# A change to a kernel

A Trainium2 kernel in raw Bass. Each change is traced through the code before it is run; then its result is given, and at the end why.

## The inputs

From the reference program:

~~~python
kernel_name = 'mk_adj_resnorm_d2_adj_r2_a765ba'
_drawn_inputs = setup_inputs
def setup_inputs(seed: int=0):
    np.random.seed(seed)
    _w = jnp.asarray
    def _rec_inputs():
        import jax
        import jax.numpy as jnp
        _gk = jax.random.key(seed)
        x = -0.0005207 + 1.001 * jax.random.normal(jax.random.fold_in(_gk, 1), (2048, 256), jnp.float32)
        _w = (1.0 + jnp.arange(2048, dtype=jnp.float32)) ** (-0.5)
        _w = _w / _w.mean()
        _pij = jnp.clip(0.00195312 * _w[:, None] * _w[None, :], 0.0, 1.0)
        _a = jax.random.uniform(jax.random.fold_in(_gk, 2), (2048, 2048)) < _pij
        adj = _a.astype(jnp.int32)
        return (x, adj)
    x, adj = _rec_inputs()
    def _L0_gnn_setup():
        import jax, jax.numpy as jnp
        import numpy as np
        HEAD_SIZE = 8
        QK_DIM = 256
        V_DIM = 256
        N = 2048
        ATT_DIM = QK_DIM // HEAD_SIZE
        SCALE = ATT_DIM ** (-0.5)
        NEG_FILL = jnp.float32(-9000000000000000.0)
        key = jax.random.key(seed)
        k1, k2, k3, k4 = jax.random.split(key, 4)
        x1 = jax.random.normal(k1, (N, QK_DIM), dtype=jnp.float32)
        x2 = jax.random.normal(k2, (N, QK_DIM), dtype=jnp.float32)
        v = jax.random.normal(k3, (N, V_DIM), dtype=jnp.float32)
        adj = jax.random.randint(k4, (N, N), 0, 2, dtype=jnp.int32)
        return {'x1': x1, 'x2': x2, 'v': v, 'adj': adj}
    _L0_gnn_all = _L0_gnn_setup()
    _L0_gnn_in = {k: v for k, v in _L0_gnn_all.items() if k in ('x2', 'v')}
    del _L0_gnn_all
    def _L1_gnn_setup():
        import jax, jax.numpy as jnp
        import numpy as np
        B, IN_F, OUT_F, H = (1024, 256, 256, 8)
        D = OUT_F // H
        key = jax.random.key(seed)
        ks = jax.random.split(key, 4)
        x = jax.random.normal(ks[0], (B, IN_F), dtype=jnp.float32)
        W_w = jax.random.normal(ks[1], (OUT_F, IN_F), dtype=jnp.float32) * (1.0 / np.sqrt(IN_F))
        W_b = jnp.zeros((OUT_F,), dtype=jnp.float32)
        a = jax.random.normal(ks[2], (2 * D, 1), dtype=jnp.float32) * 0.1
        adj = jax.random.randint(ks[3], (B, B), 0, 2, dtype=jnp.int32)
        return {'x': x, 'adj': adj, 'W_w': W_w, 'W_b': W_b, 'a': a}
    _L1_gnn_all = _L1_gnn_setup()
    _L1_gnn_in = {k: v for k, v in _L1_gnn_all.items() if k in ('W_w', 'W_b', 'a')}
    del _L1_gnn_all
    return {'x': x, 'adj': adj, 'L0_gnn_x2': _L0_gnn_in['x2'], 'L0_gnn_v': _L0_gnn_in['v'], 'L1_gnn_W_w': _L1_gnn_in['W_w'], 'L1_gnn_W_b': _L1_gnn_in['W_b'], 'L1_gnn_a': _L1_gnn_in['a']}
def setup_inputs(seed=0):
    import zlib
    import numpy as np
    out = dict(_drawn_inputs(seed))
    spreads = {'L1_gnn_W_b': (0.0, 0.1)}
    factors = {}
    for name, (base, spread) in spreads.items():
        noise = np.random.default_rng([zlib.crc32(name.encode()), seed]).standard_normal(out[name].shape)
        drawn = base * np.exp(spread * noise) if base else spread * noise
        out[name] = jnp.asarray(drawn.astype(out[name].dtype))
    for name, factor in factors.items():
        out[name] = (out[name] * factor).astype(out[name].dtype)
    return out
~~~

## The kernel

This version passes the check below. Parts that the changes do not touch are left out, as marked.

~~~python
from contextlib import ExitStack
import concourse.bass as bass
from concourse import mybir
F32 = mybir.dt.float32
BF16 = mybir.dt.bfloat16
I32 = mybir.dt.int32
I16 = mybir.dt.int16
ALU = mybir.AluOpType
ACT = mybir.ActivationFunctionType
AX_X = mybir.AxisListType.X
ts = bass.ts
P = 128
H = 8
SLOPE = 0.2
EPS = 1e-5
NEG0 = 9000000000000000.0
NEG1 = 1000000000.0
STEPS = (1 + 3 * H + 5, 1 + 5 * H + 8)
ELU_AT = 1 + 5 * H + 1
BIG = 2.0 ** 100
TINY = 1e-30
TOP = 8
RUN = 16
RING = (24, 44)
TURNED = 24
WEIGHTED = (3, 10)
PLACES_AHEAD = 64
SLOTS = (2048, 1024, 760, 648, 559, 508, 469, 450, 425, 405, 373, 358, 344, 333, 325, 315)
SEGS = (16,) + (8,) * 2 + (4,) * 7 + (2,) * 6
BIG_TILE = 0
BIG_CHUNKS = SLOTS[BIG_TILE] // P
GROUPS = ((1,), (0,), (10, 11, 12, 13), (7, 8, 9), (4, 5, 6), (2, 3), (14, 15))
KEEP = (24, 0, 16, 16, 24, 24, 16)
BIG_GROUP = 1
SECOND = (0, 1, 2, 3, 4, 5, 6)
REACH = (32, 128, 32, 32, 32, 32, 32)
RUN_ON = 10
LAND_ON = 4
TURN_ON = 7
AHEAD = 1.5
FORESIGHT = 0.1
V_FIRST = 15
LATER = {"rows": 20.0, ("weigh", 0): 20.0, ("sums", 0): 2.0, ("fill", 0): 2.0, "flags": -20.0, "evac": 5.0, ("diagonal", 0): 5.0,
         "norm": 5.0, "shift": -1.0, ("gather", 0): -1.0, "queries": -0.5, "turn_pens": -20.0, "emit": 5.0, "refine": 5.0, "mean_v": 5.0,
         "move_big": -20.0, "move": 5.0}
def paired(g):
    return all(SEGS[t] == 2 for t in GROUPS[g])
def sorted_by(g):
    return sum(i != BIG_GROUP and not paired(i) for i in range(g + 1))
class Steps:
    def __init__(self, eng, sem, base=0):
        self.eng, self.sem, self.base, self.n = eng, sem, base, 0
    def did(self, ins):
        ins.then_inc(self.sem, 1)
        self.n += 1
    def wait(self, but=0):
        if self.base + self.n - but > 0:
            self.eng.wait_ge(self.sem, self.base + self.n - but)
# ... lines 59 to 61 left out
        self.k0, self.q0, self.C, self.start, self.c_first, self.c_end = [], [], [], {}, {}, {}
# ... lines 63 to 134 left out
    def reporting(self, b):
        return b + self.reports[b:].index(True)
    def reports_by(self, b):
        return sum(self.reports[:self.reporting(b) + 1])
    def weighed_into(self, b):
        n0 = self.batch0[1, 0]
        return b % WEIGHTED[0] if b < n0 else (b - n0) % WEIGHTED[1]
    def place_before(self, b):
        return max([i for i in range(b) if self.weighed_into(i) == self.weighed_into(b)], default=None)
    def behind(self, q, by=RUN_ON):
        return sum(self.qs[1][i] + self.C[g] + by <= q for i, g in enumerate(SECOND))
    def stored(self, layer, q):
        i = [i for i, q0 in enumerate(self.qs[layer]) if q0 <= q][-1]
        return self.q0[self.groups[layer][i]] + q - self.qs[layer][i]
    def tile_of(self, layer, k):
        return self.order.index(self.order_of[layer][k])
    def turn_of_k(self, layer, k):
        return [i for i, k0 in enumerate(self.ks[layer]) if k0 <= k][-1]
    def last_chunk(self, layer, k):
        i = self.turn_of_k(layer, k)
        t = self.order_of[layer][k]
        return self.qs[layer][i] + self.c_end[t] - 1
    def pieces_by(self, g):
        return sum(len(self.pieces[i]) for i in range(g + 1))
    def group_of_k(self, k):
        return [g for g in range(len(GROUPS)) if self.k0[g] <= k][-1]
    def group_of_q(self, q):
        return [g for g in range(len(GROUPS)) if self.q0[g] <= q][-1]
    def sel_first(self, t):
        return [u for u, (q, k, _, _) in enumerate(self.sels[0]) if self.order[k] == t][0]
    def found_by(self, q):
        g = self.group_of_q(q)
        if g == BIG_GROUP:
            return g + (q - self.q0[g]) // 4 + 1
        return g + 1 + (3 if g > BIG_GROUP else 0)
    def ended_in(self, layer, turn, i):
        c0, m = self.batches[layer, turn][i]
        g = self.groups[layer][turn]
        return [self.ks[layer][turn] + j for j, t in enumerate(GROUPS[g]) if c0 < self.c_end[t] <= c0 + m]
class Order:
    def __init__(self):
        self.stages, self.last = {}, {}
    def put(self, engine, time, rank, stage, *after, lag=0.08, holds=None, frees=None):
        after = {a for a in after if a}
        rank += LATER.get(stage[:2], LATER.get(stage[0], 0.0))
        if stage[0] in self.last:
            after.add(self.last[stage[0]])
        self.last[stage[0]] = stage
        self.stages[stage] = (engine, time, rank, after, lag, holds, frees)
    def chains(self, followers):
        open_ends = {stage: len(followers.get(stage, [])) for stage in self.stages}
        done = [stage for stage, n in open_ends.items() if n == 0]
        chain = {}
        for stage in done:
            engine, time, _, after, lag, _, _ = self.stages[stage]
            chain[stage] = time + max((chain[f] + (0.0 if self.stages[f][0] == engine else lag) for f in followers.get(stage, [])), default=0.0)
            for a in after:
                open_ends[a] -= 1
                if open_ends[a] == 0:
                    done.append(a)
        return chain
    def flat(self):
        followers, missing, ready = {}, {}, {}
        for stage, (_, _, _, after, _, _, _) in self.stages.items():
# ... lines 199 to 210 left out
        def earliest(stage):
            holds = self.stages[stage][5]
            return max(ready[stage], free[holds]) if holds else ready[stage]
# ... lines 214 to 233 left out
def all_stages(plan):
    NG, NK, NQ = len(GROUPS), len(plan.order), plan.n_chunks
    o = Order()
    put = o.put
    parts_of = [4 if SEGS[t] > 4 else 2 for t in plan.order]
    where = [(layer, g, i) for layer in range(2) for g in range(NG) for i in range(len(plan.batches[layer, g]))]
    def last_rows(k):
        return ("rows", k, parts_of[k] - 1, parts_of[k])
    def piece(i):
        return [p for g in range(NG) for p in plan.pieces[g] if p[1] == i][0]
    def listed(q):
        g = plan.group_of_q(q)
        return ("find_big", (q - plan.q0[g]) // 4 * 4 + 3) if g == BIG_GROUP else ("find", g)
    def turned(layer, q):
        if layer:
            return ("choose", plan.sel_of[1][q][-1])
        u = plan.sel_of[0][q][-1]
        return [("copy_edges", a, m) for g in range(NG) for a, m in plan.quads[g] if a <= u < a + m][0]
    def last_pens(name, g):
        return (name, g, len(plan.pen_turns[g]) - 1)
    def scored(b):
        _, g, i = where[b]
        return ("score", 0, g, i // 2 * 2)
    def last_sums(layer, k):
        return ("sums",) + [w for w in where if w[0] == layer and k in plan.ended_in(*w)][0]
    def list_stages(g):
        n, k0, rank = len(GROUPS[g]), plan.k0[g], g - AHEAD
# ... lines 261 to 289 left out
    def gather_stages(layer, turn):
        for q in range(plan.qs[layer][turn], plan.qs[layer][turn] + plan.C[plan.groups[layer][turn]]):
            after = [("weigh",) + where[plan.batch_of[layer, q - RING[layer]]]] if q >= RING[layer] else []
            if layer == 0:
                after += [listed(q), ("mean_v", 3) if q >= V_FIRST else None]
            else:
                after += [("store", NK - 1), ("weigh",) + where[len(where) // 2 - 1], ("back", 1, plan.behind(q) - 1) if plan.behind(q) else None,
                          ("turn", 1, plan.behind(q, TURN_ON) - 1) if plan.behind(q, TURN_ON) else None]
            put("POOL", 1.25, 100 * layer + turn, ("gather", layer, q), *after, lag=2.0 if layer else 3.1)
    def edge_stages(layer, turn):
        g = plan.groups[layer][turn]
        n, rank = layer * NG + turn, 100 * layer + turn
# ... lines 302 to 339 left out
    def tile_stages(layer, k, rank):
# ... lines 341 to 351 left out
            put("SP", 0.5, rank - 2, ("store", k), ("evac", k), lag=2.2)
            g = plan.group_of_k(k)
            if k == plan.k0[g] + len(GROUPS[g]) - 1:
                put("POOL", 0.7, rank - 0.3, ("spread", g), ("evac", k))
        else:
            put("DVE", 0.7, rank - 0.2, ("norm_a", k), end, ("emit", k - 4) if k >= 4 else ("normed", NK - 4 + k))
            put("ACT", 0.9, rank - 0.3, ("elu", k), ("norm_a", k), ("norm_b", k - 2) if k >= 2 else None)
            put("DVE", 0.95, rank - 0.2, ("norm_b", k), ("elu", k))
            put("ACT", 1.0, rank - 0.3, ("spread_of_b", k), ("norm_b", k))
            if k % 2:
                put("ACT", 0.5, rank - 0.3, ("guess", k // 2), ("spread_of_b", k))
                put("DVE", 0.8, rank - 0.3, ("refine", k // 2), ("guess", k // 2))
            put("ACT", 0.6, rank - 0.3, ("emit", k), ("refine", k // 2), ("out", k - 2) if k >= 2 else None)
            put("SP", 0.5, rank - 2, ("out", k), ("emit", k), lag=2.2)
    put("SP", 0.0, 0.0, ("v",), lag=18.0)
    put("SP", 6.0, 0.5, ("w",), lag=14.0)
    put("PE", 2.2, 0.0, ("sum_w",), ("w",), ("copy_mean", 0))
    put("ACT", 0.7, 0.0, ("copy_w",), ("sum_w",))
    put("POOL", 5.8, 0.0, ("split_b",), ("copy_w",))
# ... lines 371 to 398 left out
def ends_layer(k):
    return k >= len(SLOTS) - len(GROUPS[-1])
def bank_of(n):
    return 1 if n >= len(GROUPS) - 1 and (n - len(GROUPS) + 1) % 2 == 0 else 0
def bank_before(plan, n):
    same = [i for i in range(n) if bank_of(i) == bank_of(n)]
    return plan.batch0[divmod(same[-1] + 1, len(GROUPS))] if same else 0
def general_pass(nc, block, x, xT, adj, kT, v, wT, w_b, a, out, sdT_dram, needed, out_stored, seen):
    N, C = x.shape
    D = C // H
    NT = N // P
    NB = N // 512
    SCALE = float(D) ** -0.5
    with ExitStack() as ctx:
        def sb(name, shape, dt=F32):
            return ctx.enter_context(nc.sbuf_tensor(name, shape, dt))
        def psum(name, shape):
            return ctx.enter_context(nc.psum_tensor(name, shape, F32))
        def sem(name):
            return ctx.enter_context(nc.semaphore(name))
# ... lines 419 to 438 left out
        rstd = sb("rstd", [P, NT])
# ... lines 440 to 455 left out
        S = [{n: sem(f"{n}{layer}") for n in names} for layer in range(2)]
# ... lines 457 to 463 left out
        sd_copied = sem("sd_copied")
        sd_stored = sem("sd_stored")
        out_done = sem("out_done")
        @block.sync
        def _(sp):
            for stored in out_stored:
                sp.wait_ge(stored, 16 * (NT // 2))
            with sp.If(seen["sp"] > 0):
                sp.dma_start(big[0:D, :, :], kT.rearrange("(h d) n -> d h n", d=D)).then_inc(loaded, 16)
                sp.dma_start(val[:], v.rearrange("(t p) c -> p t c", p=P)).then_inc(loaded, 16)
                sp.dma_start(res[:], x.rearrange("(t p) c -> p t c", p=P)).then_inc(loaded, 16)
                sp.dma_start(wT_sb[:], wT.rearrange("(k p) c -> p k c", p=P)).then_inc(loaded, 16)
                sp.dma_start(bias_row[:], w_b.rearrange("(a c) -> a c", a=1)).then_inc(loaded, 16)
                sp.dma_start(a_b[:], a.rearrange("k b -> b k").to_broadcast([P, 2 * D])).then_inc(loaded, 16)
                sp.wait_ge(sd_copied, NT)
                sp.wait_ge(norm_ready, 1)
                sp.dma_start(sdT_dram, sdT[:]).then_inc(sd_stored, 16)
                sp.wait_ge(sd_stored, 16)
                sp.dma_start(big[:], sdT_dram.rearrange("(a h) n -> a h n", a=1).to_broadcast([P, H, N])).then_inc(layer1_loaded, 16)
                sp.wait_ge(norm_ready, 2)
                sp.dma_start(out.rearrange("(t p) c -> p t c", p=P), res[:]).then_inc(out_done, 16)
                sp.wait_ge(out_done, 16)
        @block.gpsimd
        def _(pool):
            with pool.If(pool.value_load(needed, min_val=0, max_val=1) > 0):
                for stored in out_stored:
                    pool.wait_ge(stored, 16 * (NT // 2))
                nc.gpsimd.memset(ident[:], 0.0).then_inc(const_ready, 1)
                pool.wait_ge(const_ready, 1)
                nc.gpsimd.affine_select(out=ident[:], in_=ident[:], compare_op=ALU.not_equal, fill=1.0, base=0,
                                        pattern=[[-1, P]], channel_multiplier=1).then_inc(const_ready, 1)
                nc.gpsimd.memset(ones_row[:], 1.0).then_inc(const_ready, 1)
                for layer in range(2):
                    s = S[layer]
                    if layer == 1:
                        pool.wait_ge(S[0]["adj_used"], NT + 1)
                    with pool.Fori(0, NT) as t:
                        pool.wait_ge(s["adj_used"], t + 1)
                        pool.dma_start(adj_tile[:], adj[ts(t, P), :]).then_inc(s["adj_loaded"], 16)
                        if layer == 0:
                            pool.wait_ge(s["q_used"], t + 1)
                            pool.dma_start(q_tile[:], xT[:, ts(t, P)].rearrange("(h d) n -> d h n", d=D)).then_inc(s["q_loaded"], 16)
        @block.tensor
        def _(pe):
            with pe.If(pe.value_load(needed, min_val=0, max_val=1) > 0):
                for stored in out_stored:
                    pe.wait_ge(stored, 16 * (NT // 2))
                pe.wait_ge(const_ready, 3)
                pe.wait_ge(loaded, 96)
                for layer in range(2):
                    s = S[layer]
                    for name in ("turned", "summed"):
                        pe.sem_inc(s[name], 1)
                    if layer == 1:
                        pe.wait_ge(norm_ready, 1)
                        for t in range(NT):
                            if t >= 1:
                                pe.wait_ge(xt_copied, t)
                            for k in range(2):
                                last = nc.tensor.transpose(ps_t[:, 0, k * P:(k + 1) * P], res[:, t, k * P:(k + 1) * P], ident[:])
                            last.then_inc(xt_ready, 1)
                            pe.wait_ge(xt_copied, t + 1)
                            if t >= 1:
                                pe.wait_ge(h_copied, t)
                            for k in range(2):
                                nc.tensor.matmul(ps_m[:, 0:C], xt_sb[:, k, :], wT_sb[:, k, :], start=(k == 0), stop=False)
                            nc.tensor.matmul(ps_m[:, 0:C], ones_row[:], bias_row[:], start=False, stop=True).then_inc(h_ready, 1)
                        for t in range(NT):
                            pe.wait_ge(hstep, 4 * (t + 1))
                            if t >= 1:
                                pe.wait_ge(sd_copied, t)
                            nc.tensor.transpose(ps_o[0:H, 0:P], sdst[:, t, :], ident[:]).then_inc(sd_turned, 1)
                        pe.wait_ge(sd_copied, NT)
                    with pe.Fori(0, NT) as t:
                        for h in range(H):
                            n = t * H + h
                            if layer == 0:
                                if h == 0:
                                    pe.wait_ge(s["q_loaded"], 16 * t + 16)
                                pe.wait_ge(s["scores_read"], n + 1)
                                for b in range(NB):
                                    last = nc.tensor.matmul(ps_s[:, ts(b, 512)], q_tile[:, h, :], big[0:D, h, ts(b, 512)], start=True, stop=True)
                                last.then_inc(s["scores_ready"], 1)
                            pe.wait_ge(s["probs_ready"], n + 2)
                            for g in range(NT // 4):
                                pe.wait_ge(s["turn_copied"], 4 * n + max(g - 1, 0) + 1)
                                for j in range(4):
                                    last = nc.tensor.transpose(ps_t[:, g % 2, ts(j, P)], prob[:, ts(4 * g + j, P)], ident[:])
                                last.then_inc(s["turned"], 1)
                            pe.wait_ge(s["turn_copied"], 4 * n + 4 + 1)
                            if h == 0:
                                pe.wait_ge(s["att_ready"], t + 1)
                            for m in range(NT):
                                last = nc.tensor.matmul(ps_o[:, ts(h, D)], probT[:, m, :], val[:, m, ts(h, D)], start=(m == 0), stop=(m == NT - 1))
                            last.then_inc(s["summed"], 1)
        @block.scalar
        def _(act):
            with act.If(seen["act"] > 0):
                for stored in out_stored:
                    act.wait_ge(stored, 16 * (NT // 2))
                for layer in range(2):
                    s = S[layer]
                    for name in ("turn_copied", "probs_ready"):
                        act.sem_inc(s[name], 1)
                    if layer == 1:
                        for t in range(NT):
                            act.wait_ge(xt_ready, t + 1)
                            if t >= 1:
                                act.wait_ge(h_ready, t)
                            nc.scalar.copy(xt_sb[:].rearrange("p k n -> p (k n)"), ps_t[:, 0, 0:2 * P]).then_inc(xt_copied, 1)
                            act.wait_ge(h_ready, t + 1)
                            nc.scalar.copy(val[:, t, :], ps_m[:, 0:C]).then_inc(h_copied, 1)
                        for t in range(NT):
                            act.wait_ge(sd_turned, t + 1)
                            nc.scalar.copy(sdT[:, ts(t, P)], ps_o[0:H, 0:P]).then_inc(sd_copied, 1)
                        act.wait_ge(layer1_loaded, 16)
                    with act.Fori(0, NT) as t:
                        for h in range(H):
                            n = t * H + h
                            if layer == 1:
                                act.wait_ge(s["turned"], 4 * n + 1)
                                nc.scalar.activation(prob[:], big[:, h, :], ACT.Identity, bias=ssrc[:, t, h:h + 1]).then_inc(s["pre_ready"], 1)
                            act.wait_ge(s["max_ready"], n + 1)
                            if layer == 0:
                                act.wait_ge(s["turned"], 4 * n + 1)
                            nc.scalar.activation(prob[:], score[:], ACT.Exp, bias=nmax[:], accum_out=rsum[:]).then_inc(s["probs_ready"], 1)
                            for g in range(NT // 4):
                                act.wait_ge(s["turned"], 4 * n + g + 2)
                                if g == 0:
                                    act.wait_ge(s["summed"], n + 1)
                                nc.scalar.copy(probT[:, ts(g, 4), :].rearrange("p m r -> p (m r)"), ps_t[:, g % 2, :]).then_inc(s["turn_copied"], 1)
                        if layer == 1:
                            act.wait_ge(s["step"], STEPS[1] * t + ELU_AT + 1)
                            nc.scalar.activation(neg_part[:], neg_part[:], ACT.Exp).then_inc(s["exp_ready"], 1)
                    act.wait_ge(s["var_ready"], 1)
                    nc.scalar.activation(std[:], std[:], ACT.Sqrt).then_inc(s["std_ready"], 1)
        @block.vector
        def _(dve):
            with dve.If(seen["dve"] > 0):
                for stored in out_stored:
                    dve.wait_ge(stored, 16 * (NT // 2))
                dve.wait_ge(loaded, 96)
                for layer in range(2):
                    s = S[layer]
                    for name in ("adj_used", "q_used", "scores_read", "att_ready", "step"):
                        dve.sem_inc(s[name], 1)
                    if layer == 1:
# ... lines 611 to 619 left out
                    with dve.Fori(0, NT) as t:
# ... lines 621 to 626 left out
                        for h in range(H):
# ... lines 628 to 640 left out
                            st.wait()
                            nc.vector.tensor_reduce(nmax[:], score[:], AX_X, ALU.max, negate=True).then_inc(s["max_ready"], 1)
                            dve.wait_ge(s["probs_ready"], n + 2)
                            st.did(nc.vector.reciprocal(rinv[:], rsum[:]))
# ... lines 645 to 673 left out
                    nc.vector.tensor_scalar(std[:], var[:], 1.0 / C, EPS, ALU.mult, ALU.add).then_inc(s["var_ready"], 1)
# ... lines 675 to 680 left out
def edge_pass(nc, block, x, adj, kv, w_nat, wT, w_b, a, out, table, needed, out_stored):
    seen = {}
    N, C = x.shape
    D = C // H
    NT = N // P
    D1 = D + 1
    CV = H * D1
    CG = CV + H
    CX = CG + H
    SCALE = float(D) ** -0.5
    plan = Plan()
    NG = len(GROUPS)
    MAXG = max(len(g) for g in GROUPS)
    MAXK = max(KEEP)
    M0 = TOP * SEGS[BIG_TILE] * 2
    with ExitStack() as ctx:
        def sb(name, shape, dt=F32):
            return ctx.enter_context(nc.sbuf_tensor(name, shape, dt))
        def psum(name, shape):
            return ctx.enter_context(nc.psum_tensor(name, shape, F32))
        def sem(name):
            return ctx.enter_context(nc.semaphore(name))
# ... lines 703 to 765 left out
        slot_e = sb("e_slot_e", [P, 2, 2 * M0])
# ... lines 767 to 783 left out
        prod = sb("e_prod", [P, 2, 2 * C])
# ... lines 785 to 789 left out
        weighted_0 = sb("e_weighted", [P, WEIGHTED[0], 2 * CV])
        left_flat = left[:].rearrange("p a b k c -> p (a b k c)")
        weighted = [weighted_0[:, i, :] for i in range(WEIGHTED[0])] + [left_flat[:, C + i * 2 * CV:C + (i + 1) * 2 * CV] for i in range(WEIGHTED[1] - WEIGHTED[0])]
        rden = sb("e_rden", [P, H])
        y = sb("e_y", [P, 4, C])
        below_zero = left[:, 0, 0, 0, :]
        elu = prod[:, 0, :].rearrange("p (i c) -> p i c", c=C)
        y_out = prod[:, 1, :].rearrange("p (i c) -> p i c", c=C)
        xts = [sb("e_xt", [P, C]), count0]
        norms = sb("e_norms", [P, 3, 4])
        total, neg_mean, squares = norms[:, 0, :], norms[:, 1, :], norms[:, 2, :]
        var_eps = sb("e_var_eps", [P, 4])
        minus_half = sb("e_minus_half", [P, 1])
        eps = sb("e_eps", [P, 1])
# ... lines 804 to 806 left out
        rstd = sb("e_rstd", [P, 4])
        shift = sb("e_shift", [P, 4])
# ... lines 809 to 818 left out
        S = {}
        def s(name):
            if name not in S:
                S[name] = sem("e_" + name)
            return S[name]
# ... lines 824 to 837 left out
        def turn_bank_free(eng, stage):
            at_least(eng, "turns_copied", turns_before[stage])
            at_least(eng, "src_added", src_turns_before[stage])
        def edges_turned(u):
            return [turns_before[st] for st in turns_before if st[0] == "turn_edges" and st[1] <= u < st[1] + st[2]][0]
        def pens_turned(g):
            return turns_before["turn_pens", g, len(plan.pen_turns[g]) - 1]
        def sel(u):
            return sel_rows[:, u * P:(u + 1) * P]
        def tiles_in(layer, q):
            return [(u, *plan.sels[layer][u][1:]) for u in plan.sel_of[layer][q]]
        def landing(layer, q):
            return ring_loaded[q % RING[0] if layer == 0 else q % RING[1] // 2]
        def arrived(eng, layer, q):
            if layer == 0:
                eng.wait_ge(landing(0, q), 16 * (q // RING[0] + 1))
            else:
                before = len([i for i in range(plan.n_chunks) if i % RING[0] == q % RING[1] // 2])
                both = 32 if q | 1 < plan.n_chunks else 16
                eng.wait_ge(landing(1, q), 16 * before + 32 * (q // RING[1]) + both)
        def at_least(eng, name, n):
            if n > 0:
                eng.wait_ge(s(name), n)
        def lens(g):
            return len(GROUPS[g]), plan.k0[g], plan.q0[g], plan.C[g]
        def turns(layer, turn):
            g = plan.groups[layer][turn]
            return g, layer * NG + turn, plan.ks[layer][turn], plan.qs[layer][turn], plan.C[g]
        def pens_at(g, i):
            at = plan.pens_at[g][i]
            return at, at + P + (2 - i) * REACH[g]
        def width(g):
            return 3 if g == BIG_GROUP else KEEP[g] + (4 if paired(g) else 3)
        def places(g):
            return 0 if g == BIG_GROUP else KEEP[g]
        def selection(layer, u, m):
            if layer and u < PLACES_AHEAD:
                return search[:, u:u + m, :]
            at = u - PLACES_AHEAD if layer else u % TURNED
            return sel_edges[:, at:at + m, :]
        def codes_in(ap):
            return ap.bitcast(I16).rearrange("p (n e) -> p n e", e=2)[:, :, 0]
        def codes_of(ap):
            return ap.bitcast(I16).rearrange("p k (c e) -> p k c e", e=2)[:, :, :, 0]
        def upper(ap):
            return ap.bitcast(BF16).rearrange("p k (c e) -> p k c e", e=2)[:, :, :, 1]
        def norm_bank(k):
            return pq[1] if k == NT - 1 else pt
        def row_bank(k):
            return pq[0] if k == NT - 1 else pj
        def by_head(ap):
            return ap.rearrange("p (h d) -> p h d", d=D)
        @block.sync
        def _(sp):
            def load_adj(k):
                t = plan.order[k]
                if k >= 2:
                    sp.wait_ge(s("sgn_ready"), k - 1)
                sp.dma_start(adj_tile[:, k % 2, :], adj[t * P:(t + 1) * P, :]).then_inc(adj_loaded[k % 2], 16)
            def load_x(g):
                n, k0, _, _ = lens(g)
                t0 = GROUPS[g][0]
                sp.dma_start(xres[:, k0:k0 + n, :], x[t0 * P:(t0 + n) * P, :].rearrange("(t p) c -> p t c", p=P)).then_inc(x_loaded[g], 16)
            load_adj(0)
            load_adj(1)
            load_x(1)
            sp.dma_start(v_all.rearrange("p (t c) -> p t c", c=CV), kv[:, C:C + CV].rearrange("(t p) c -> p t c", p=P)).then_inc(s("v_loaded"), 16)
            load_adj(2)
            load_adj(3)
            for stage in stages:
                if stage[0] == "load" and stage[1] >= 4:
                    load_adj(stage[1])
                elif stage[0] == "w":
                    sp.wait_ge(s("cleared"), 4)
                    sp.dma_start(w_sb[:], w_nat.rearrange("(k p) c -> p k c", p=P)).then_inc(s("w_loaded"), 16)
                    sp.dma_start(b_col[:].unsqueeze(2), w_b.rearrange("(o p a) -> p o a", p=P, a=1), allow_slow_non_contiguous=True).then_inc(s("w_loaded"), 16)
                    for k in range(2):
                        sp.dma_start(w_ext[:, k, 0:CV].rearrange("p (h e) -> p h e", e=D1)[:, :, 0:D], wT[k * P:(k + 1) * P, :].rearrange("p (h d) -> p h d", d=D)).then_inc(s("w_loaded"), 16)
                    sp.dma_start(b_row[:, 0:CV].rearrange("p (h e) -> p h e", e=D1)[:, :, 0:D], w_b.rearrange("(a h d) -> a h d", a=1, d=D).to_broadcast([3, H, D])).then_inc(s("w_loaded"), 16)
                    for i in range(4):
                        for j in range(2):
                            sp.dma_start(a_places[i * D:(i + 1) * D, :, j * H + i:j * H + i + 1], a[(1 - j) * D:(2 - j) * D, :].unsqueeze(1).to_broadcast([D, 2, 1]), allow_slow_non_contiguous=True).then_inc(s("w_loaded"), 16)
                elif stage[0] == "x" and stage[1] >= 2:
                    load_x(stage[1])
                elif stage[0] == "store":
                    k = stage[1]
                    t = plan.order[k]
                    sp.wait_ge(s("row_ready"), k + 1)
                    sp.dma_start(table[t * P:(t + 1) * P, :], hx[:, k % 2, :]).then_inc(table_stored[k % 2], 16)
                elif stage[0] == "out":
                    k = stage[1]
                    t = plan.order_of[1][k]
                    if k == NT - 1:
                        seen["sp"] = sp.value_load(needed, min_val=0, max_val=1)
                    sp.wait_ge(s("emitted"), k + 1)
                    sp.dma_start(out[t * P:(t + 1) * P, :], y_out[:, k % 2, :]).then_inc(out_stored[k % 2], 16)
        @block.gpsimd
        def _(pool):
            own = Steps(pool, s("pool_step"))
            nc.gpsimd.iota(val_codes[:, 0, :], pattern=[[1, N]], base=1, channel_multiplier=0, allow_small_or_imprecise_dtypes=True).then_inc(s("const_ready"), 1)
            own.did(nc.gpsimd.iota(first_rows[:], pattern=[[0, 1]], base=P * plan.order[0], channel_multiplier=1))
            own.did(nc.gpsimd.memset(ident[:], 0.0))
# ... lines 940 to 972 left out
            for stage in stages:
                if stage[0] == "gather":
# ... lines 975 to 991 left out
                    nc.gpsimd.indirect_dma_start(out=rings[layer][:, q % RING[layer], :], out_offset=None, in_=kv if layer == 0 else table,
                                                 in_offset=bass.IndirectOffsetOnAxis(ap=col_i[:, plan.stored(layer, q):plan.stored(layer, q) + 1], axis=0)).then_inc(landing(layer, q), 16)
                elif stage[0] == "left_1":
                    g = stage[1]
# ... lines 996 to 1073 left out
        def _(act):
            own = Steps(act, s("act_step"))
            nc.scalar.preload_act_table_set("natural_log_exp_and_others")
            for stage in stages:
# ... lines 1078 to 1094 left out
                elif stage[0] == "check":
                    g = stage[1]
                    n, k0, _, _ = lens(g)
                    K = KEEP[g]
# ... lines 1099 to 1107 left out
                elif stage[0] == "diagonal":
# ... lines 1109 to 1113 left out
                    at_least(act, "sums_read", n - 2)
                    nc.scalar.activation(diagonal[:, n % 3, :], ident[:], ACT.Copy, scale=filled[:, at:at + 1]).then_inc(s("diagonal_ready"), 1)
                elif stage[0] == "far":
                    _, k, i, c0, n = stage
                    act.wait_ge(s("mid_ready"), plan.group_of_k(k) + 1)
                    at_least(act, "sel_ready", i - 1)
                    nc.scalar.activation(far[:, i % 2, 0:n * P], val_codes[:, 0, c0 * P:(c0 + n) * P], ACT.Abs, bias=mid[:, k:k + 1], scale=-1.0).then_inc(s("far_ready"), 1)
                elif stage[0] == "copy_big":
                    c = stage[1]
                    act.wait_ge(s("slots_moved"), c + 1)
                    at_least(act, "slots_used", c - 1)
                    nc.scalar.copy(slot_e[:, c % 2, :], place_banks[c % 2][:, 0:2 * M0]).then_inc(s("slots_copied"), 1)
                elif stage[0] == "copy_pens":
                    g, i = stage[1:3]
                    CH = plan.C[g] * H
# ... lines 1129 to 1143 left out
                elif stage[0] == "copy_mean":
                    act.wait_ge(s("mean_summed"), stage[1] + 1)
                    at_least(act, "sums_read", stage[1] * NT)
                    nc.scalar.activation(mean_row[:], pj[:, 0:CV], ACT.Copy, scale=(1.0, 1.0 / N)[stage[1]]).then_inc(s("mean_ready"), 1)
                elif stage[0] == "exp":
                    layer, turn = stage[1:3]
                    g, n, _, _, _ = turns(layer, turn)
                    CH = plan.C[g] * H
                    act.wait_ge(s("shifted_ready"), n + 1)
                    at_least(act, "weight_turned", n)
                    nc.scalar.activation(weight_t[0:CH, :], shifted[0:CH, :], ACT.Exp, scale=SCALE if layer == 0 else 1.0).then_inc(s("exp_ready"), 1)
                elif stage[0] == "spread_of":
                    k = stage[1]
# ... lines 1157 to 1162 left out
                    own.wait()
                    nc.scalar.activation(xts[k % 2][:], y[:, k % 4, :], ACT.Square, bias=neg_mean[:, one], accum_out=squares[:, one]).then_inc(s("var_ready"), 1)
                    act.wait_ge(s("var_ready"), k + 1)
                elif stage[0] == "spread_of_b":
                    k = stage[1]
                    one = slice(k % 4, k % 4 + 1)
                    act.wait_ge(s("z_ready"), NT + k + 1)
                    own.did(nc.scalar.activation(neg_mean[:, one], total[:, one], ACT.Copy, scale=-1.0 / C))
                    own.wait()
                    nc.scalar.activation(elu[:, k % 2, :], y[:, k % 4, :], ACT.Square, bias=neg_mean[:, one], accum_out=squares[:, one]).then_inc(s("var_ready"), 1)
                    act.wait_ge(s("var_ready"), NT + k + 1)
                elif stage[0] == "normed" and not ends_layer(stage[1]):
                    k = stage[1]
                    act.wait_ge(s("shift_ready"), k + 1)
                    nc.scalar.activation(xres[:, k, :], y[:, k % 4, :], ACT.Identity, bias=shift[:, k % 4:k % 4 + 1], scale=rstd[:, k % 4:k % 4 + 1]).then_inc(s("normed"), 1)
                elif stage[0] == "copy_norm":
                    k = stage[1]
# ... lines 1180 to 1183 left out
                    own.did(nc.scalar.activation(xts[k % 2][:, 0:P], norm_bank(k)[:, 0:P], ACT.Copy, accum_out=x_sums[:, 0, k:k + 1]))
                    nc.scalar.activation(xts[k % 2][:, P:C], norm_bank(k)[:, P:C], ACT.Copy, accum_out=x_sums[:, 1, k:k + 1]).then_inc(s("turns_copied"), 1)
                    own.wait()
                elif stage[0] == "evac":
# ... lines 1188 to 1192 left out
                    nc.scalar.copy(src_parts[:, 0, k, :], row_bank(k)[:, CG:CX]).then_inc(s("h_ready"), 1)
                elif stage[0] == "elu":
                    k = stage[1]
                    act.wait_ge(s("sums_read"), NT + k + 1)
                    own.did(nc.scalar.activation(below_zero, y[:, k % 4, :], ACT.Relu, scale=-1.0))
                    own.wait()
                    at_least(act, "elu_used", k - 1)
                    nc.scalar.activation(elu[:, k % 2, :], below_zero, ACT.Exp, scale=-1.0).then_inc(s("elu_ready"), 1)
                    act.wait_ge(s("elu_ready"), k + 1)
                elif stage[0] == "guess":
                    j = stage[1]
                    two = slice(j % 2 * 2, j % 2 * 2 + 2)
                    act.wait_ge(s("const_ready"), N_CONST)
                    own.did(nc.scalar.activation(log_var[:, two], squares[:, two], ACT.Ln, bias=eps[:], scale=1.0 / C))
                    own.wait()
                    nc.scalar.activation(guess[:, two], log_var[:, two], ACT.Exp, scale=-0.5).then_inc(s("guess_ready"), 1)
                elif stage[0] == "emit":
                    k = stage[1]
                    if k == NT - 1:
                        seen["act"] = act.value_load(needed, min_val=0, max_val=1)
                    act.wait_ge(s("refined"), k // 2 + 1)
                    if k >= 2:
                        act.wait_ge(out_stored[k % 2], 16 * (k // 2))
                    nc.scalar.activation(y_out[:, k % 2, :], y[:, k % 4, :], ACT.Identity, bias=shift[:, k % 4:k % 4 + 1], scale=rstd[:, k % 4:k % 4 + 1]).then_inc(s("emitted"), 1)
        @block.tensor
        def _(pe):
            for stage in stages:
                if stage[0] == "prefix":
                    g = stage[1]
                    n, k0, _, _ = lens(g)
# ... lines 1223 to 1228 left out
                elif stage[0] == "move":
                    g = stage[1]
                    n, k0, q0, C_g = lens(g)
                    W = width(g)
# ... lines 1233 to 1255 left out
                elif stage[0] == "turn_pens":
                    g, i = stage[1:3]
                    CH, X = plan.C[g] * H, REACH[g]
# ... lines 1259 to 1329 left out
                elif stage[0] == "turn":
                    layer, turn = stage[1:3]
                    g, n, _, _, _ = turns(layer, turn)
                    CH = plan.C[g] * H
# ... lines 1334 to 1340 left out
                elif stage[0] == "back":
                    layer, turn = stage[1:3]
                    g, n, _, _, _ = turns(layer, turn)
                    CH = plan.C[g] * H
# ... lines 1345 to 1396 left out
        def _(dve):
            v = nc.vector
            st = Steps(dve, s("dve_step"))
            def with_x(layer, k):
                return v.scalar_tensor_tensor(out=y[:, k % 4, :], in0=y[:, k % 4, :], scalar=1.0, in1=xres[:, plan.tile_of(layer, k), :],
                                              op0=ALU.mult, op1=ALU.add, accum_out=total[:, k % 4:k % 4 + 1])
            def divide(n, k):
                dve.wait_ge(s("sums_done"), plan.reports_by(plan.batch_of[n // NT, plan.last_chunk(n // NT, k)]))
                sums = po[n % 2][:, 0:CV].rearrange("p (h d) -> p h d", d=D1)
                st.did(v.reciprocal(rden[:], sums[:, :, D]))
                st.wait()
                v.tensor_tensor(by_head(y[:, k % 4, :]), sums[:, :, 0:D], rden[:].unsqueeze(2).to_broadcast([P, H, D]), ALU.mult).then_inc(s("sums_read"), 1)
                dve.wait_ge(s("sums_read"), n + 1)
# ... lines 1410 to 1412 left out
            for stage in stages:
# ... lines 1414 to 1481 left out
                elif stage[0] == "place":
                    g = stage[1]
                    n, k0, _, _ = lens(g)
                    K, W = places(g), width(g)
# ... lines 1486 to 1500 left out
                elif stage[0] == "pack":
                    g = stage[1]
                    n, k0, _, _ = lens(g)
                    K, W = places(g), width(g)
# ... lines 1505 to 1518 left out
                elif stage[0] == "find":
# ... lines 1520 to 1532 left out
                    else:
                        K, W = KEEP[g], width(g)
# ... lines 1535 to 1606 left out
                elif stage[0] == "scan":
                    layer, turn = stage[1:3]
                    g, n, _, _, _ = turns(layer, turn)
                    CH, X = plan.C[g] * H, REACH[g]
# ... lines 1611 to 1664 left out
                elif stage[0] == "normed" and ends_layer(stage[1]):
# ... lines 1666 to 1668 left out
                    dve.wait_ge(s("shift_ready"), k + 1)
                    v.tensor_scalar(xres[:, k, :], y[:, k % 4, :], neg_mean[:, one], rstd[:, one], ALU.add, ALU.mult).then_inc(s("normed"), 1)
                elif stage[0] == "norm_a":
                    k = stage[1]
                    if k < 4:
                        dve.wait_ge(s("normed"), NT - 3 + k)
                    at_least(dve, "emitted", k - 3)
                    divide(NT + k, k)
                elif stage[0] == "norm_b":
                    k = stage[1]
                    dve.wait_ge(s("elu_ready"), k + 1)
                    v.scalar_tensor_tensor(out=y[:, k % 4, :], in0=elu[:, k % 2, :], scalar=-1.0, in1=y[:, k % 4, :], op0=ALU.add, op1=ALU.max).then_inc(s("elu_used"), 1)
                    dve.wait_ge(s("elu_used"), k + 1)
                    with_x(1, k).then_inc(s("z_ready"), 1)
                elif stage[0] == "refine":
                    j = stage[1]
                    two = slice(j % 2 * 2, j % 2 * 2 + 2)
                    if j == NT // 2 - 1:
# ... lines 1687 to 1693 left out
                    st.wait()
                    v.tensor_tensor(shift[:, two], neg_mean[:, two], rstd[:, two], ALU.mult).then_inc(s("refined"), 1)
                    dve.wait_ge(s("refined"), j + 1)
                elif stage[0] == "column_sums":
# ... lines 1698 to 1709 left out
N_BELOW = 2
N_W = 13
DIAG_STEP = 20
N_LIST = 32
N_CONST = 51
def resnorm_gnn(nc, x, xT, adj, kv, kT, v, w_nat, wT, w_b, a, out, table, sdT_dram):
    with nc.sbuf_tensor("needed", [1, 1], I32) as needed:
        with nc.semaphore("out_stored_even") as even, nc.semaphore("out_stored_odd") as odd:
            with nc.Block() as block:
                seen = edge_pass(nc, block, x, adj, kv, w_nat, wT, w_b, a, out, table, needed[:], [even, odd])
                general_pass(nc, block, x, xT, adj, kT, v, wT, w_b, a, out, sdT_dram, needed[:], [even, odd], seen)
def kernel(x, adj, L0_gnn_x2, L0_gnn_v, L1_gnn_W_w, L1_gnn_W_b, L1_gnn_a):
    import numpy as np
    import concourse.bacc as bacc
    from concourse.bass_utils import run_bass_kernel_spmd
    nc = bacc.Bacc("TRN2", target_bir_lowering=False, num_devices=1)
    x, x2, v, w = (np.asarray(t) for t in (x, L0_gnn_x2, L0_gnn_v, L1_gnn_W_w))
    by_head = v.reshape(v.shape[0], H, -1)
    kv = np.concatenate([x2, np.concatenate([by_head, np.ones_like(by_head[:, :, :1])], axis=2).reshape(v.shape[0], -1)], axis=1)
    laid_out = {
        "x": x, "xT": x.T, "adj": adj, "kv": kv, "kT": x2.T, "v": v,
        "w_nat": w, "wT": w.T, "w_b": L1_gnn_W_b, "a": L1_gnn_a,
    }
    arrays, args = {}, []
    for name, arr in laid_out.items():
        arr = np.ascontiguousarray(arr)
        arrays[f"in_{name}"] = arr
        args.append(nc.dram_tensor(f"in_{name}", arr.shape, mybir.dt.from_np(arr.dtype), kind="ExternalInput").ap())
    N, C = x.shape
    args.append(nc.dram_tensor("out_0", x.shape, F32, kind="ExternalOutput").ap())
    args.append(nc.dram_tensor("table", (N, C + 2 * H), F32, kind="Internal").ap())
    args.append(nc.dram_tensor("sdT_dram", (H, N), F32, kind="Internal").ap())
    resnorm_gnn(nc, *args)
    return run_bass_kernel_spmd(nc, [arrays], core_ids=[0]).results[0]["out_0"]
~~~

## The check

Each version is built for the chip and then run in the instruction-level simulator with its race detector on. The run must end, and the outputs must be finite and agree with the reference within bounds. A version can fail by a data race, a semaphore race, a deadlock, NaN or inf, wrong values, a read of memory that it has not written, or a refusal by the build. The simulator fills memory that was never written with NaN and refuses most reads of bytes that still belong to an earlier tile.

## Change 1, to the kernel above

~~~diff
--- before.py
+++ after.py
@@ -355,13 +355,13 @@
                 put("POOL", 0.7, rank - 0.3, ("spread", g), ("evac", k))
         else:
             put("DVE", 0.7, rank - 0.2, ("norm_a", k), end, ("emit", k - 4) if k >= 4 else ("normed", NK - 4 + k))
-            put("ACT", 0.9, rank - 0.3, ("elu", k), ("norm_a", k), ("norm_b", k - 2) if k >= 2 else None)
+            put("ACT", 0.9, rank - 0.3, ("elu", k), ("norm_a", k), ("norm_b", k - 4) if k >= 4 else None)
             put("DVE", 0.95, rank - 0.2, ("norm_b", k), ("elu", k))
             put("ACT", 1.0, rank - 0.3, ("spread_of_b", k), ("norm_b", k))
             if k % 2:
                 put("ACT", 0.5, rank - 0.3, ("guess", k // 2), ("spread_of_b", k))
                 put("DVE", 0.8, rank - 0.3, ("refine", k // 2), ("guess", k // 2))
-            put("ACT", 0.6, rank - 0.3, ("emit", k), ("refine", k // 2), ("out", k - 2) if k >= 2 else None)
+            put("ACT", 0.6, rank - 0.3, ("emit", k), ("refine", k // 2), ("out", k - 4) if k >= 4 else None)
             put("SP", 0.5, rank - 2, ("out", k), ("emit", k), lag=2.2)
     put("SP", 0.0, 0.0, ("v",), lag=18.0)
     put("SP", 6.0, 0.5, ("w",), lag=14.0)
@@ -793,8 +793,8 @@
         rden = sb("e_rden", [P, H])
         y = sb("e_y", [P, 4, C])
         below_zero = left[:, 0, 0, 0, :]
-        elu = prod[:, 0, :].rearrange("p (i c) -> p i c", c=C)
-        y_out = prod[:, 1, :].rearrange("p (i c) -> p i c", c=C)
+        elu = prod[:].rearrange("p a (i c) -> p (a i) c", c=C)
+        y_out = slot_e[:].rearrange("p a (i c) -> p (a i) c", c=C)
         xts = [sb("e_xt", [P, C]), count0]
         norms = sb("e_norms", [P, 3, 4])
         total, neg_mean, squares = norms[:, 0, :], norms[:, 1, :], norms[:, 2, :]
@@ -930,7 +930,7 @@
                     if k == NT - 1:
                         seen["sp"] = sp.value_load(needed, min_val=0, max_val=1)
                     sp.wait_ge(s("emitted"), k + 1)
-                    sp.dma_start(out[t * P:(t + 1) * P, :], y_out[:, k % 2, :]).then_inc(out_stored[k % 2], 16)
+                    sp.dma_start(out[t * P:(t + 1) * P, :], y_out[:, k % 4, :]).then_inc(out_stored[k % 2], 16)
         @block.gpsimd
         def _(pool):
             own = Steps(pool, s("pool_step"))
@@ -1169,7 +1169,7 @@
                     act.wait_ge(s("z_ready"), NT + k + 1)
                     own.did(nc.scalar.activation(neg_mean[:, one], total[:, one], ACT.Copy, scale=-1.0 / C))
                     own.wait()
-                    nc.scalar.activation(elu[:, k % 2, :], y[:, k % 4, :], ACT.Square, bias=neg_mean[:, one], accum_out=squares[:, one]).then_inc(s("var_ready"), 1)
+                    nc.scalar.activation(elu[:, k % 4, :], y[:, k % 4, :], ACT.Square, bias=neg_mean[:, one], accum_out=squares[:, one]).then_inc(s("var_ready"), 1)
                     act.wait_ge(s("var_ready"), NT + k + 1)
                 elif stage[0] == "normed" and not ends_layer(stage[1]):
                     k = stage[1]
@@ -1196,8 +1196,8 @@
                     act.wait_ge(s("sums_read"), NT + k + 1)
                     own.did(nc.scalar.activation(below_zero, y[:, k % 4, :], ACT.Relu, scale=-1.0))
                     own.wait()
-                    at_least(act, "elu_used", k - 1)
-                    nc.scalar.activation(elu[:, k % 2, :], below_zero, ACT.Exp, scale=-1.0).then_inc(s("elu_ready"), 1)
+                    at_least(act, "elu_used", k - 3)
+                    nc.scalar.activation(elu[:, k % 4, :], below_zero, ACT.Exp, scale=-1.0).then_inc(s("elu_ready"), 1)
                     act.wait_ge(s("elu_ready"), k + 1)
                 elif stage[0] == "guess":
                     j = stage[1]
@@ -1211,9 +1211,9 @@
                     if k == NT - 1:
                         seen["act"] = act.value_load(needed, min_val=0, max_val=1)
                     act.wait_ge(s("refined"), k // 2 + 1)
-                    if k >= 2:
-                        act.wait_ge(out_stored[k % 2], 16 * (k // 2))
-                    nc.scalar.activation(y_out[:, k % 2, :], y[:, k % 4, :], ACT.Identity, bias=shift[:, k % 4:k % 4 + 1], scale=rstd[:, k % 4:k % 4 + 1]).then_inc(s("emitted"), 1)
+                    if k >= 4:
+                        act.wait_ge(out_stored[k % 2], 16 * (k // 2 - 1))
+                    nc.scalar.activation(y_out[:, k % 4, :], y[:, k % 4, :], ACT.Identity, bias=shift[:, k % 4:k % 4 + 1], scale=rstd[:, k % 4:k % 4 + 1]).then_inc(s("emitted"), 1)
         @block.tensor
         def _(pe):
             for stage in stages:
@@ -1677,7 +1677,7 @@
                 elif stage[0] == "norm_b":
                     k = stage[1]
                     dve.wait_ge(s("elu_ready"), k + 1)
-                    v.scalar_tensor_tensor(out=y[:, k % 4, :], in0=elu[:, k % 2, :], scalar=-1.0, in1=y[:, k % 4, :], op0=ALU.add, op1=ALU.max).then_inc(s("elu_used"), 1)
+                    v.scalar_tensor_tensor(out=y[:, k % 4, :], in0=elu[:, k % 4, :], scalar=-1.0, in1=y[:, k % 4, :], op0=ALU.add, op1=ALU.max).then_inc(s("elu_used"), 1)
                     dve.wait_ge(s("elu_used"), k + 1)
                     with_x(1, k).then_inc(s("z_ready"), 1)
                 elif stage[0] == "refine":
~~~

### Trace

1. The hunks in the diff's order.
 - all_stages: the plan edge of `("elu", k)` goes from `("norm_b", k - 2)` to `k - 4`. The edge of `("emit", k)` goes from `("out", k - 2)` to `("out", k - 4)`.
 - Buffers: `elu` becomes all of `prod`, four rows. `y_out` moves to `slot_e`, four rows.
 - SP: the `out` DMA reads `y_out[:, k % 4, :]`. The semaphore stays `out_stored[k % 2]`.
 - ACT spread_of_b: the Square writes `elu[:, k % 4, :]`.
 - ACT elu: `elu_used` is awaited at k - 3, and the Exp writes `elu[:, k % 4, :]`.
 - ACT emit: from k = 4 on, `out_stored[k % 2]` is awaited at `16 * (k // 2 - 1)`. The write goes to `y_out[:, k % 4, :]`.
 - DVE norm_b: reads `elu[:, k % 4, :]`.

2. Plan edges: can the looser order make a cycle? `norm_a` k still comes after `("emit", k - 4)`. `elu` k comes after `norm_a` k and `norm_b` k - 4, and `emit` k after `out` k - 4. Every edge points to a smaller k or to an earlier stage of the same k. `flat` is partly left out, but the printed dependences are acyclic, and each runtime wait in the changed stages names a stage that precedes it. No deadlock shows.

3. Shapes: does each new view split evenly? M0 = TOP * SEGS[0] * 2 = 8 * 16 * 2 = 256, so `slot_e` is [128, 2, 512] in fp32. C = 256, so `"p a (i c) -> p (a i) c"` gives i = 2 and four rows of 256 at a uniform step. `prod` is [P, 2, 2 * C] = [128, 2, 512], with the same result. Both groupings are contiguous, and nothing new is allocated. The operands are SBUF fp32 tiles starting at partition 0, legal for ACT, DVE and DMA.

4. The `elu` ring: is a row overwritten early? At k = 0..3, `at_least(act, "elu_used", k - 3)` is no wait, and rows 0..3 are fresh. At k = 4 the wait is for 1, so norm_b 0 has read row 0. At k = 15 it is 12, so norm_b 11 is done, and row 3 was last read by norm_b 11. The Square of spread_of_b k - 4 also writes that row. It is followed by `act.wait_ge(s("var_ready"), NT + k + 1)` on ACT. It lies before elu k because norm_a k needs emit k - 4, which needs refine, guess and spread_of_b of that tile. The reads in norm_b take the same index. This ring holds.

5. Does `prod` row 2 or 3 collide with an older user? The earlier version wrote `prod[:, 1, :]` as `y_out` and `prod[:, 0, :]` as `elu`. Now elu 2 and 3 enter the second half. Their ACT work comes after `sums_read` at NT + 3 for k = 2, in layer 1's final stages. The code that fills `prod` for the scores is left out, so nothing more is claimed about it. No printed line puts a reader there that late.

6. `slot_e` under its new name: ACT writes it in `copy_big`, with `at_least(act, "slots_used", c - 1)`. The readers that raise `slots_used` are left out. They serve the big tile's list. `emit` 0 comes after `refined`, which follows layer 1's sums. The lists must exist before those sums. Nothing printed reads `slot_e` during the output stage. The exact semaphore chain from its last reader to emit 0 is not printed in full.

7. The single tile `below_zero`: elu k writes it with Relu, reads it in Exp, then waits `elu_ready` at k + 1. The next elu is on the same engine after that wait, so this closes.

8. The slots of `y`, `total`, `squares`, `shift` and `rstd` stay at k % 4. `at_least(dve, "emitted", k - 3)` in norm_a holds them until emit k - 4 has finished. For k = 4 the value is 1, meaning emit 0. Closed.

9. The output ring: what does the new wait count? Even stores:
 - `out` 0 adds 16 to `out_stored[0]` in 16 parts.
 - emit 2 has no wait on `out_stored`, since k < 4. It writes row 2 and raises `emitted` to 3.
 - SP then passes `sp.wait_ge(s("emitted"), 3)` and issues `out` 2 from row 2. SP has no wait on the completion of `out` 0.
 - So `out` 0 and `out` 2 may both be in flight, and both raise `out_stored[0]`.
 - emit 4 waits `16 * (4 // 2 - 1)` = 16 on `out_stored[0]`, then overwrites row 0, the source of `out` 0.

 Is that 16 surely made by `out` 0? The Trainium skill's DMA page states that completion is not FIFO per issuing engine, that a DMA's sixteen increments come from engines finishing independently, and that two DMAs in flight on one semaphore can meet a wait together before the earlier has landed. Here 10 parts of `out` 0 and 6 of `out` 2 reach 16, or all 16 come from `out` 2.

10. Does some other line order the two stores? In the earlier text, emit 2 waited `out_stored[0] >= 16`, so `out` 2 could only be issued after `out` 0 had landed. That wait is gone. The edge `("out", k - 4)` belongs to the plan and waits for nothing on the machine. `norm_a` waits on `emitted`, which ACT raises, not the DMA. SP's only wait before each store is on `emitted`. No printed line closes it.

11. Middle and last trips. k = 8: the wait is 48 on `out_stored[0]`, while outs 0, 2, 4, 6 total 64. Out 6 needs only emit 6, which itself waited for 32 and not for out 4. So outs 4 and 6 may both be open, and the third 16 is ambiguous. k = 15: the wait is 96 on `out_stored[1]`, with outs 1 to 13 totalling 112. Out 13 may supply parts meant for out 11. The same fault recurs from k = 4 onward.

12. How this differs from sound uses in the same text: `load_adj` waits `sgn_ready` before reusing its parity semaphore, and `arrived` in layer 1 waits for `both` = 32 of a pair. The closing waits of 16 * (NT // 2) = 128 in `general_pass` demand the full total, so they remain sound. Only the emit wait asks for part of a count with two contributors open.

13. Weighing. The ring sizes, views and the `elu` waits hold. The fault is the wait in emit from k = 4: increments of two unordered stores on one parity semaphore can meet it. Overwriting the source row of a live store would be its consequence, a data race, but the ambiguous wait comes first, and it stands whichever store happens to finish first. The order of `slot_e`'s old readers is a lesser uncertainty. The version is expected to fail with a semaphore race on `out_stored`.

Verdict before the run: it fails with a semaphore race (chance of passing: 6 in 100).

### Result

The version failed with a semaphore race.

~~~text
SemaphoreRace: Activation (I-1936) waits for semaphore $100 out_stored_even >= 16, which can be met by SP (I-136) (incremented it to 16) and also by SP (I-140) (incremented it to 32): on hardware the wait may pass after either.
~~~

## Trying a fix

Step 9 found it: I-1936 is emit 4's wait for 16 on `out_stored_even`; SP's I-136 and I-140 are `out` 0 and `out` 2, simultaneously open. Each of the four `y_out` rows needs its own semaphore, with all counts, including `general_pass`, following.

~~~diff
--- before.py
+++ after.py
@@ -468,5 +468,5 @@
         def _(sp):
             for stored in out_stored:
-                sp.wait_ge(stored, 16 * (NT // 2))
+                sp.wait_ge(stored, 16 * (NT // 4))
             with sp.If(seen["sp"] > 0):
                 sp.dma_start(big[0:D, :, :], kT.rearrange("(h d) n -> d h n", d=D)).then_inc(loaded, 16)
@@ -488,5 +488,5 @@
             with pool.If(pool.value_load(needed, min_val=0, max_val=1) > 0):
                 for stored in out_stored:
-                    pool.wait_ge(stored, 16 * (NT // 2))
+                    pool.wait_ge(stored, 16 * (NT // 4))
                 nc.gpsimd.memset(ident[:], 0.0).then_inc(const_ready, 1)
                 pool.wait_ge(const_ready, 1)
@@ -508,5 +508,5 @@
             with pe.If(pe.value_load(needed, min_val=0, max_val=1) > 0):
                 for stored in out_stored:
-                    pe.wait_ge(stored, 16 * (NT // 2))
+                    pe.wait_ge(stored, 16 * (NT // 4))
                 pe.wait_ge(const_ready, 3)
                 pe.wait_ge(loaded, 96)
@@ -561,5 +561,5 @@
             with act.If(seen["act"] > 0):
                 for stored in out_stored:
-                    act.wait_ge(stored, 16 * (NT // 2))
+                    act.wait_ge(stored, 16 * (NT // 4))
                 for layer in range(2):
                     s = S[layer]
@@ -602,5 +602,5 @@
             with dve.If(seen["dve"] > 0):
                 for stored in out_stored:
-                    dve.wait_ge(stored, 16 * (NT // 2))
+                    dve.wait_ge(stored, 16 * (NT // 4))
                 dve.wait_ge(loaded, 96)
                 for layer in range(2):
@@ -931,5 +931,5 @@
                         seen["sp"] = sp.value_load(needed, min_val=0, max_val=1)
                     sp.wait_ge(s("emitted"), k + 1)
-                    sp.dma_start(out[t * P:(t + 1) * P, :], y_out[:, k % 4, :]).then_inc(out_stored[k % 2], 16)
+                    sp.dma_start(out[t * P:(t + 1) * P, :], y_out[:, k % 4, :]).then_inc(out_stored[k % 4], 16)
         @block.gpsimd
         def _(pool):
@@ -1213,5 +1213,5 @@
                     act.wait_ge(s("refined"), k // 2 + 1)
                     if k >= 4:
-                        act.wait_ge(out_stored[k % 2], 16 * (k // 2 - 1))
+                        act.wait_ge(out_stored[k % 4], 16 * (k // 4))
                     nc.scalar.activation(y_out[:, k % 4, :], y[:, k % 4, :], ACT.Identity, bias=shift[:, k % 4:k % 4 + 1], scale=rstd[:, k % 4:k % 4 + 1]).then_inc(s("emitted"), 1)
         @block.tensor
@@ -1715,8 +1715,8 @@
 def resnorm_gnn(nc, x, xT, adj, kv, kT, v, w_nat, wT, w_b, a, out, table, sdT_dram):
     with nc.sbuf_tensor("needed", [1, 1], I32) as needed:
-        with nc.semaphore("out_stored_even") as even, nc.semaphore("out_stored_odd") as odd:
+        with nc.semaphore("out_stored_0") as out_0, nc.semaphore("out_stored_1") as out_1, nc.semaphore("out_stored_2") as out_2, nc.semaphore("out_stored_3") as out_3:
             with nc.Block() as block:
-                seen = edge_pass(nc, block, x, adj, kv, w_nat, wT, w_b, a, out, table, needed[:], [even, odd])
-                general_pass(nc, block, x, xT, adj, kT, v, wT, w_b, a, out, sdT_dram, needed[:], [even, odd], seen)
+                seen = edge_pass(nc, block, x, adj, kv, w_nat, wT, w_b, a, out, table, needed[:], [out_0, out_1, out_2, out_3])
+                general_pass(nc, block, x, xT, adj, kT, v, wT, w_b, a, out, sdT_dram, needed[:], [out_0, out_1, out_2, out_3], seen)
 def kernel(x, adj, L0_gnn_x2, L0_gnn_v, L1_gnn_W_w, L1_gnn_W_b, L1_gnn_a):
     import numpy as np
~~~

Before emit k exactly k // 4 stores can have raised its row's semaphore, and the next store there needs emit k, so each wait asks for the full total. With NT = 16, four stores per semaphore give the closing 64. Two more semaphores must fit. The remaining risk is the reuse of `slot_e`, whose last readers are not printed, and of `prod`; both are likely ordered by the layer 1 chain. Chance of passing: 85 in 100.

The patched version passed the check.

The pass confirms the separate semaphores together with the counts in `emit`; no hunk was tested alone, and the patched version was not run on a chip. The closing waits of 64 on Pool, PE, ACT and DVE stand inside an `If` on `needed` (SP's stand before its `If`), and nothing printed shows that the run entered it; they rest on the count of four stores per semaphore. It cures the fault: only one store per semaphore is open, the four rows stay, and no overlap is given up. "needs its own semaphore" is too strong, since an SP wait for the previous store of the same parity would also remove the ambiguity. No other printed place needs mending.

## Why change 1 failed

The deciding rule is in the message and in the Trainium skill's DMA page: two DMAs in flight on one semaphore can meet a wait before the earlier has landed. Before the change, `emit` 2 waited for 16 on that semaphore, so store 2 could not be issued before store 0 had landed. By that page a chip may let `emit` 4 overwrite row 0 while store 0 still reads it (not run).

The trace in hindsight. Steps 9 and 10 decided it.

Step 2 is false in "Every edge points to a smaller k or to an earlier stage of the same k": `emit` 0 follows `refine` 0, which follows `spread_of_b` 1 through `guess` 0, and `norm_a` 0 follows `("normed", 12)`. No cycle results.

Step 9 is false in "or all 16 come from `out` 2". If both stores use the same 16 engines, the strongly ordered increment keeps store 0's part ahead on each; a mixture such as 10 and 6 remains possible.

Step 12's "Only the emit wait" rests on left-out lines, as do steps 5 and 6. The patched version leaves the new roles of `prod` and `slot_e` as they were and passes, which settles their reuse in the simulator alone.

To carry over. When a ring of DMA buffers is deepened, check for each wait on a completion semaphore that every DMA it does not count is ordered after the wait or after the completion of the DMAs it counts. A parity semaphore that was sound at depth two is ambiguous at depth four unless such an order is kept.
